# A change to a kernel

A Trainium2 kernel in Tile for eight cores. Each change is traced through the code before it is run; then its result is given, and at the end why.

## The reference

~~~python
import numpy as np
import jax
import jax.numpy as jnp
def _softmax(x, axis=-1):
    return jax.nn.softmax(x, axis=axis)
def _gelu(x):
    return jax.nn.gelu(x, approximate=True)
def _silu(x):
    return jax.nn.silu(x)
def _sigmoid(x):
    return jax.nn.sigmoid(x)
def _layernorm(x, axis=-1, eps=1e-05):
    m = jnp.mean(x, axis=axis, keepdims=True)
    v = jnp.var(x, axis=axis, keepdims=True)
    return (x - m) / jnp.sqrt(v + eps)
def _scatter_add(tgt, idx, src, axis=0):
    return tgt.at[idx].add(src)
def _segment_sum(src, seg, n):
    return jax.ops.segment_sum(src, seg, n)
kernel_name = 'mk_vit_tower_d1_tok_img768_r4_7cfedf'
def setup_float32(seed: int=0):
    np.random.seed(seed)
    _w = jnp.asarray
    def _rec_inputs():
        import jax
        import jax.numpy as jnp
        _rk = jax.random.key(0)
        x = -0.000147625 + 0.999875 * jax.random.normal(jax.random.fold_in(_rk, 1), (64, 12, 224, 224), jnp.float32)
        return x
    x = _rec_inputs()
    def _L0_tok_setup():
        import jax, jax.numpy as jnp
        import numpy as np
        IMG = 224
        PATCH = 16
        EMBED = 192
        C = 12
        B = 64
        key = jax.random.key(0)
        k1, k2 = jax.random.split(key)
        x = jax.random.normal(k1, (B, C, IMG, IMG), dtype=jnp.float32)
        channel_weights = jax.random.normal(k2, (C, EMBED), dtype=jnp.float32)
        return {'x': x, 'channel_weights': channel_weights}
    _L0_tok_all = _L0_tok_setup()
    _L0_tok_in = {k: v for k, v in _L0_tok_all.items() if k in ('channel_weights',)}
    del _L0_tok_all
    def _L0_attn_setup():
        import jax, jax.numpy as jnp
        import numpy as np
        import math
        DIM = 192
        NUM_HEADS = 12
        HEAD_DIM = DIM // NUM_HEADS
        ORDER = 2
        SCALE = HEAD_DIM ** (-0.5)
        key = jax.random.key(0)
        ks = jax.random.split(key, 5)
        B, N, C = (8, 256, DIM)
        x = jax.random.normal(ks[0], (B, N, C), dtype=jnp.float32)
        w_qkv = jax.random.normal(ks[1], (C, 3 * C), dtype=jnp.float32) * C ** (-0.5)
        w_proj = jax.random.normal(ks[2], (C, C), dtype=jnp.float32) * C ** (-0.5)
        b_proj = jax.random.normal(ks[3], (C,), dtype=jnp.float32) * 0.02
        return {'x': x, 'w_qkv': w_qkv, 'w_proj': w_proj, 'b_proj': b_proj}
    _L0_attn_all = _L0_attn_setup()
    _L0_attn_in = {k: v for k, v in _L0_attn_all.items() if k in ('w_qkv', 'w_proj', 'b_proj')}
    del _L0_attn_all
    def _L0_ffn_setup():
        import jax, jax.numpy as jnp
        import numpy as np
        E, C, F, K = (8, 192, 768, 2)
        key = jax.random.key(0)
        k0, k1, k2, k3 = jax.random.split(key, 4)
        B, T = (8, 512)
        return {'x': jax.random.normal(k0, (B, T, C), jnp.float32), 'router_w': jax.random.normal(k1, (E, C), jnp.float32) * 0.02, 'w1': jax.random.normal(k2, (E, C, F), jnp.float32) * 0.02, 'b1': jnp.zeros((E, F), jnp.float32), 'w2': jax.random.normal(k3, (E, F, C), jnp.float32) * 0.02, 'b2': jnp.zeros((E, C), jnp.float32)}
    _L0_ffn_all = _L0_ffn_setup()
    _L0_ffn_in = {k: v for k, v in _L0_ffn_all.items() if k in ('router_w', 'w1', 'b1', 'w2', 'b2')}
    del _L0_ffn_all
    return {'x': x, 'L0_tok_channel_weights': _L0_tok_in['channel_weights'], 'L0_attn_w_qkv': _L0_attn_in['w_qkv'], 'L0_attn_w_proj': _L0_attn_in['w_proj'], 'L0_attn_b_proj': _L0_attn_in['b_proj'], 'L0_ffn_router_w': _L0_ffn_in['router_w'], 'L0_ffn_w1': _L0_ffn_in['w1'], 'L0_ffn_b1': _L0_ffn_in['b1'], 'L0_ffn_w2': _L0_ffn_in['w2'], 'L0_ffn_b2': _L0_ffn_in['b2']}
def reference_float32(x, L0_tok_channel_weights, L0_attn_w_qkv, L0_attn_w_proj, L0_attn_b_proj, L0_ffn_router_w, L0_ffn_w1, L0_ffn_b1, L0_ffn_w2, L0_ffn_b2):
    import jax
    import jax.numpy as jnp
    def _L0_tok_ref(x, channel_weights):
        import jax, jax.numpy as jnp
        import numpy as np
        IMG = 224
        PATCH = 16
        EMBED = 192
        C = 12
        B = 64
        Bb, Cc, H, W = x.shape
        K = PATCH
        n = H // K
        pooled = x.reshape(Bb, Cc, n, K, n, K).sum(axis=(3, 5))
        out = jnp.einsum('bcij,ce->bije', pooled, channel_weights)
        return out.reshape(Bb, n * n, EMBED)
    def _L0_attn_ref(x, w_qkv, w_proj, b_proj):
        import jax, jax.numpy as jnp
        import numpy as np
        import math
        DIM = 192
        NUM_HEADS = 12
        HEAD_DIM = DIM // NUM_HEADS
        ORDER = 2
        SCALE = HEAD_DIM ** (-0.5)
        B, N, C = x.shape
        H, Dh = (NUM_HEADS, HEAD_DIM)
        qkv = (x @ w_qkv).reshape(B, N, 3, H, Dh)
        qkv = jnp.transpose(qkv, (2, 0, 3, 1, 4))
        q, k, v = (qkv[0], qkv[1], qkv[2])
        q = q * SCALE
        qk = jnp.einsum('bhnd,bhmd->bhnm', q, k)
        attn = jnp.ones_like(qk)
        x_power = qk
        for i in range(1, ORDER + 1):
            attn = attn + x_power / math.factorial(i)
            if i < ORDER:
                x_power = x_power * qk
        attn = jax.nn.relu(attn)
        attn = attn / jnp.sum(attn, axis=-1, keepdims=True)
        out = jnp.einsum('bhnm,bhmd->bhnd', attn, v)
        out = jnp.transpose(out, (0, 2, 1, 3)).reshape(B, N, C)
        return out @ w_proj + b_proj
    def _L0_ffn_ref(x, router_w, w1, b1, w2, b2):
        import jax, jax.numpy as jnp
        import numpy as np
        E, C, F, K = (8, 192, 768, 2)
        B, T, Cc = x.shape
        flat = x.reshape(-1, Cc)
        logits = flat @ router_w.T
        probs = jax.nn.softmax(logits.astype(jnp.float32), axis=-1)
        top_w, top_i = jax.lax.top_k(probs, K)
        top_w = (top_w / top_w.sum(-1, keepdims=True)).astype(x.dtype)
        out = jnp.zeros_like(flat)
        for e in range(E):
            w_e = jnp.sum(top_w * (top_i == e), axis=-1)[:, None]
            h = jax.nn.gelu(flat @ w1[e] + b1[e], approximate=False)
            out = out + w_e * (h @ w2[e] + b2[e])
        return out.reshape(B, T, Cc)
    h = _L0_tok_ref(x, L0_tok_channel_weights)
    h = h + _L0_attn_ref(_layernorm(h, axis=-1), L0_attn_w_qkv, L0_attn_w_proj, L0_attn_b_proj)
    h = h + _L0_ffn_ref(_layernorm(h, axis=-1), L0_ffn_router_w, L0_ffn_w1, L0_ffn_b1, L0_ffn_w2, L0_ffn_b2)
    return h
_drawn_inputs = setup_float32
def setup_float32(seed=0):
    import zlib
    import numpy as np
    out = dict(_drawn_inputs(seed))
    spreads = {'L0_ffn_b1': (0.0, 0.8), 'L0_ffn_b2': (0.0, 2.0)}
    factors = {'L0_attn_w_qkv': 8.0,
     'L0_attn_w_proj': 8.0,
     'L0_attn_b_proj': 172.344,
     'L0_ffn_router_w': 8.0,
     'L0_ffn_w1': 8.0,
     'L0_ffn_w2': 8.0}
    for name, (base, spread) in spreads.items():
        noise = np.random.default_rng([zlib.crc32(name.encode()), seed]).standard_normal(out[name].shape)
        drawn = base * np.exp(spread * noise) if base else spread * noise
        out[name] = jnp.asarray(drawn.astype(out[name].dtype))
    for name, factor in factors.items():
        out[name] = (out[name] * factor).astype(out[name].dtype)
    return out
def setup_inputs():
    return {k: jnp.asarray(v).astype(jnp.bfloat16) for k, v in setup_float32(0).items()}
def reference(**inputs):
    out = reference_float32(**{k: v.astype(jnp.float32) for k, v in inputs.items()})
    return jax.tree.map(lambda v: v.astype(jnp.bfloat16), out)
~~~

## The kernel

This version passes the check below.

~~~python
from contextlib import ExitStack
import ml_dtypes
import numpy as np
import concourse.bass as bass
import concourse.tile as tile
from concourse import mybir
from concourse.libnrt import PhysicalAddress, get_dma_mask_from_physical, logical_to_physical_core_id
F32 = mybir.dt.float32
BF = mybir.dt.bfloat16
U32 = mybir.dt.uint32
I32 = mybir.dt.int32
ALU = mybir.AluOpType
ACTF = mybir.ActivationFunctionType
AX = mybir.AxisListType
EARLY = (4, 6)
LAG = 12
SKEW = 6
FIRST = 13
START = tuple(SKEW * i for i in range(8))
NB = 8
P = 98
NH, D, C = 12, 16, 192
E, FF = 8, 768
NS = 3
ND = 6
NX = 14
NT = E * NS + ND + NX
CAP = 13 * 128
ROW = 97
NTOK = 2 * P * NB
WS = 1536
def input_shard_spec():
    return {"x": (("core_a", "core_b", "hbm"), None, None, None)}
def _consts():
    bf = np.zeros((128, 128 + 98 + 128 + 128 + 14 + 14 + 6 + 384 + 85), np.float32)
    bf[:, 0:128] = np.eye(128)
    bf[:98, 128:226] = np.triu(np.ones((98, 98)), 1)
    bf[:, 226:354] = 1.0
    bf[0, 354:482] = 1.0
    p = np.arange(128)
    bf[:112, 482:496] = p[:112, None] // 8 == np.arange(14)[None]
    bf[:112, 496:503] = p[:112, None] // 16 == np.arange(7)[None]
    bf[16:, 503:510] = p[16:, None] // 16 == 1 + np.arange(7)[None]
    bf[:96, 510:516] = p[:96, None] // 16 == np.arange(6)[None]
    bf[12, 516 + 12:900:32] = 1.0
    bf[np.arange(13), 900 + 72 + np.arange(13)] = 1.0
    f = np.zeros((128, 108), np.float32)
    p = np.arange(128)[:, None]
    f[:, 43:51] = np.arange(8)
    f[:, 51:59] = np.arange(8) * CAP
    f[:, 59:72] = np.arange(13) * 128
    f[:, 72:92] = np.arange(20)
    f[:, 104] = np.arange(128)
    f[:, 105] = 1e-5
    f[:, 106] = np.e
    ids = np.zeros((128, NB * 4 + NT + E * NS), np.int32)
    for b in range(NB):
        for u in range(2):
            for k in range(2):
                ids[:98, b * 4 + u * 2 + k] = 2 * (b * 196 + 2 * np.arange(98) + u) + k
    spare = 2 * NTOK + np.arange(128)[:, None] + 128 * np.arange(NT + E * NS)[None]
    ids[:, NB * 4:] = spare
    return bf.astype(ml_dtypes.bfloat16), f, ids
def kernel(tc, ins, outs):
    nc = tc.nc
    out = outs[0]
    x = ins["x"]
    cw = ins["L0_tok_channel_weights"]
    wqkv, wproj, bproj = ins["L0_attn_w_qkv"], ins["L0_attn_w_proj"], ins["L0_attn_b_proj"]
    rw, w1, b1, w2, b2 = (ins["L0_ffn_" + n] for n in ("router_w", "w1", "b1", "w2", "b2"))
    Xd = nc.dram_tensor("xdisp", [E * CAP, ROW], U32, kind="Internal")
    Yd = nc.dram_tensor("ydisp", [2 * NTOK + 128 * (NT + E * NS), C], BF, kind="Internal")
    xsc, ysc, early = [], [], []
    cb, cf, ci = _consts()
    cb_d, cf_d, ci_d = nc.inline_tensor(cb, "cst_b"), nc.inline_tensor(cf, "cst_f"), nc.inline_tensor(ci, "cst_i")
    const = tc.sbuf_pool(name="const", bufs=1)
    with const as cp:
        cbt = cp.tile([128, cb.shape[1]], BF, name="cbt")
        cwb = cp.tile([13, C + 8], BF, name="cwb")
        nc.scalar.dma_start(out=cbt[:], in_=cb_d[:, :])
        nc.scalar.dma_start(out=cwb[0:12, 0:C], in_=cw[:, :])
        nc.scalar.dma_start(out=cwb[12:13, 0:C], in_=bproj[:].unsqueeze(0))
        rwt_s = cp.tile([8, C], BF, name="rwt_s")
        nc.scalar.dma_start(out=rwt_s[:], in_=rw[:, :])
        wq_s = cp.tile([96, 2, 576], BF, name="wq_s")
        nc.scalar.dma_start(out=wq_s[:], in_=wqkv[:, :].rearrange("(e p) n -> p e n", e=2))
        wp_s = cp.tile([96, 2, C + 8], BF, name="wp_s")
        nc.scalar.dma_start(out=wp_s[:, :, 0:C], in_=wproj[:, :].rearrange("(e p) n -> p e n", e=2))
        cft = cp.tile([128, cf.shape[1]], F32, name="cft")
        nc.scalar.dma_start(out=cft[:], in_=cf_d[:, :])
        Agt = cp.tile([13, 3, 128], BF, name="Agt")
        nc.scalar.dma_start(out=Agt[:], in_=cb_d[0:13, 516:900].rearrange("p (g m) -> p g m", g=3))
        cit = cp.tile([128, ci.shape[1]], I32, name="cit")
        nc.scalar.dma_start(out=cit[:], in_=ci_d[:, :])
        spare = []
        for j in range(ND + NX):
            spare.append(cp.tile([128, 1], I32, name=f"spare{j}")[:].bitcast(U32))
            nc.gpsimd.tensor_copy(spare[j].bitcast(I32), cit[:, NB * 4 + j:NB * 4 + j + 1])
        ident, ltri, ones, sel0 = cbt[:, 0:128], cbt[:, 128:226], cbt[:, 226:354], cbt[:, 354:482]
        ind1, indw, mask6 = cbt[0:112, 482:496], cbt[:, 496:510].rearrange("p (v j) -> p v j", v=2), cbt[0:96, 510:516]
        iota8, ecap, iota13, iota20, iotap = (
            cft[:, 43:51], cft[:, 51:59], cft[:, 59:72], cft[:, 72:92], cft[:, 104:105])
        epst, etile = cft[:P, 105:106], cft[:P, 106:107]
        W1 = cp.tile([97, E, WS], BF, name="W1")
        W2 = cp.tile([128, E, WS], BF, name="W2")
        b2b = cp.tile([128, E, C], BF, name="b2b")
        h2 = cp.tile([P, NB, 2, C], F32, name="h2")
        gates = cp.tile([P, NB, 2, 2], F32, name="gates")
        gdl = cp.tile([P, NB, 2], F32, name="gdl")
        NR = 3
        Vp = [cp.tile([P, 2, 4, 32], BF, name=f"Vp{i}") for i in range(NR)]
        phs = [cp.tile([128, 228], BF, name=f"ph{i}") for i in range(NR)]
        pTs = [cp.tile([12, 2, P], BF, name=f"pT{i}") for i in range(2)]
        ats = [cp.tile([P, 2, 160], BF, name=f"at{i}") for i in range(5)]
        PT = [[cp.tile([P, 4 * 392 + 32], BF, name=f"P{i}{g}") for g in range(3)] for i in range(NR)]
        xgT = [cp.tile([97, 2, 128], BF, name=f"xgT{i}") for i in range(3)]
        kbd = cp.tile([96, 2, 6, 32], BF, name="kbd")
        Ss = [cp.tile([P, 8], BF, name=f"S{i}") for i in range(NB + 1)]
        nc.vector.memset(Ss[0][:], 0.0)
        rows_of = cp.tile([128, 8], F32, name="rows_of")
        nc.gpsimd.memset(kbd[:], 0.0)
        for i in range(5):
            nc.gpsimd.memset(ats[i][:, :, 156:160], 1.0)
        for i in range(NR):
            nc.gpsimd.memset(Vp[i][:], 0.0)
            nc.gpsimd.memset(Vp[i][:, :, :, 12:13], 1.0)
            nc.gpsimd.memset(phs[i][:, 196:228], 0.0)
            for g in range(3):
                nc.gpsimd.memset(PT[i][g][:, 1568:1600], 0.0)
        for i in range(3):
            nc.gpsimd.memset(xgT[i][96:97, :, :], 1.0)
        for e in range(E):
            nc.gpsimd.memset(W2[:, e, 1152:1344], 0.0)
        W1f = W1[:].rearrange("p e f -> p (e f)")
        W2f = W2[:].rearrange("p e f -> p (e f)")
        clamp = "the table clamps the expert to 0..7 and the offset to the dispatched rows"
        RT = E * CAP - 128
        ntile, gate_steps = [0], {}
        def make_gates(ys):
            eb = cp.tile([P, 1], F32, name="eb")
            nc.gpsimd.tensor_scalar(out=eb[:], in0=ys[:P, 0:1], scalar1=float(np.float32(np.e)), scalar2=float(np.float32(np.e)), op0=ALU.min, op1=ALU.max)
            nc.gpsimd.tensor_tensor(out=gdl[:], in0=eb[:].unsqueeze(2).to_broadcast([P, NB, 2]), in1=gdl[:], op=ALU.pow)
        def finish_gates(ys):
            one = cp.tile([P, 1], F32, name="one")
            nc.vector.tensor_scalar(out=one[:], in0=ys[:P, 0:1], scalar1=1.0, scalar2=1.0, op0=ALU.min, op1=ALU.max)
            nc.vector.tensor_scalar(out=gates[:, :, :, 0], in0=gdl[:], scalar1=one[:, 0:1], scalar2=None, op0=ALU.add)
            nc.vector.reciprocal(gates[:, :, :, 0], gates[:, :, :, 0])
            nc.vector.tensor_tensor(out=gates[:, :, :, 1], in0=gdl[:], in1=gates[:, :, :, 0], op=ALU.mult)
        def table_regs(engine, lo, n, top):
            _, regs = nc.values_load_multi_w_load_instructions(
                ot[0:1, lo:lo + n], engines=[engine], min_val=0, max_val=top, skip_runtime_bounds_check_because=clamp)
            return regs
        def gather(row, mask=None):
            xg32 = eg.tile([128, ROW], U32, tag="xg", name="xg")
            ld = nc.sync.dma_start(out=xg32[:], in_=Xd[row, :])
            ix = xg32[:, 96:97]
            if mask is not None:
                ix = spare[ntile[0]]
                ntile[0] += 1
            return xg32, ix, mask, ld
        def expert_tile(j, gathered, wreg, e, ek, up_of, tp_of, yp_of, late):
            xg32, ix, mask, _ = gathered
            xg = xg32[:].bitcast(BF)
            tp = tp_of(j)
            for h in range(2):
                nc.tensor.transpose(out=tp[:, h, :], in_=xg[:, h * 96:(h + 1) * 96], identity=ident)
            xt = xgT[j % 3]
            nc.vector.tensor_copy(xt[0:96, :, :], tp[:])
            yield
            w1e = W1f[:, bass.ds(wreg, 2 * FF)] if e is None else W1[:, e, :]
            wa = w1e.rearrange("p (t a n r) -> p t a r n", t=2, a=3, r=2)
            hT = ek.tile([128, 6, 128], BF, tag="hT", name="hT", bufs=3)
            up = up_of(j)
            for m in range(6):
                nc.tensor.matmul(up[:, m, :], lhsT=wa[:, 0, m // 2, m % 2, :], rhs=xt[0:97, 0, :], start=True, stop=False)
                nc.tensor.matmul(up[:, m, :], lhsT=wa[0:96, 1, m // 2, m % 2, :], rhs=xt[0:96, 1, :], start=False, stop=True)
            if mask is not None:
                nc.vector.copy_predicated(out=ix, mask=mask, data=xg32[:, 96:97])
            nc.scalar.activation(out=hT[:], in_=up[:], func=ACTF.Gelu)
            yield
            yp = yp_of(j)
            w2e = W2f[:, bass.ds(wreg, 1344)] if e is None else W2[:, e, 0:1344]
            wd = w2e.rearrange("p (m c) -> p m c", c=C)
            ys = ek.tile([128, C], BF, tag="ys", name="ys")
            if e is None:
                nc.tensor.matmul(yp[:], lhsT=sel0, rhs=wd[:, 6, :], start=True, stop=False)
            for m in range(6):
                nc.tensor.matmul(yp[:], lhsT=hT[:, m, :], rhs=wd[:, m, :], start=m == 0 and e is not None, stop=m == 5)
            if e is None:
                nc.vector.tensor_copy(ys[:], yp[:])
            else:
                nc.vector.tensor_tensor(out=ys[:], in0=yp[:], in1=b2b[:, e, :], op=ALU.add)
            if j in gate_steps:
                gate_steps.pop(j)(ys)
            if late is None:
                send(ix, ys)
            else:
                late.append((ix, ys))
        def send(ix, ys):
            sct = nc.gpsimd.indirect_dma_start(
                out=Yd[:, :], out_offset=bass.IndirectOffsetOnAxis(ap=ix[:, 0:1], axis=0),
                in_=ys[:], in_offset=None)
            for o_ in ysc:
                tc.declare_no_dep(sct.ins, o_.ins, reason="rows of distinct pairs")
            ysc.append(sct)
        def run_experts(tiles, ek, up_of, tp_of, yp_of, ahead=8, late=None):
            flow, todo, gq, j = [], list(tiles), [], 0
            while todo or gq or flow:
                while todo and len(gq) < ahead:
                    g_, wreg, e = todo.pop(0)
                    gq.append((g_ if len(g_) == 4 else gather(*g_), wreg, e))
                if gq:
                    flow.append(expert_tile(j, *gq.pop(0), ek, up_of, tp_of, yp_of, late))
                    j += 1
                for g_ in flow[::-1]:
                    try:
                        next(g_)
                    except StopIteration:
                        flow.remove(g_)
                yield
        with tc.sbuf_pool(name="ek", bufs=16) as ek, \
                tc.sbuf_pool(name="eg", bufs=24) as eg, \
                tc.psum_pool(name="ppp", bufs=1) as ppp, \
                tc.psum_pool(name="mp", bufs=3) as mp, \
                ExitStack() as four:
          scp = four.enter_context(tc.psum_pool(name="scp", bufs=1))
          pooled = ppp.tile([128, 512], F32, name="pooled")
          scores = scp.tile([128, 4, 512], F32, name="scores")
          def up_of(j):
            return upp.tile([128, 6, 128], F32, tag="up", name="up")
          def early_tp(j):
            return pooled[0:96, 0:128].bitcast(BF).rearrange("p (h n) -> p h n", h=2)
          def early_yp(j):
            return mp.tile([128, C], F32, tag="m", name="yp")
          with tc.sbuf_pool(name="xp", bufs=6) as xp, \
                tc.sbuf_pool(name="wk", bufs=3) as wk, \
                tc.sbuf_pool(name="su", bufs=1) as su:
            Gw = cp.tile([12, 36], BF, name="Gw")
            zt = su.tile([128, E * NS * ROW], U32, name="zt")
            nc.gpsimd.memset(zt[:], 0)
            nc.gpsimd.tensor_copy(zt[:].rearrange("p (s w) -> p s w", w=ROW)[:, :, 96].bitcast(I32), cit[:, NB * 4 + NT:])
            wpj = cp.tile([85, 2, C + 8], BF, name="wpj")
            def fold_weights():
                def centred(src, n, name):
                    st = su.tile([n, 6], F32, name=name + "st")
                    mv = su.tile([n, 2], F32, name=name + "mv")
                    dst = su.tile([n, C], BF, name=name)
                    nc.vector.bn_stats(out=st[:], in_=src)
                    nc.vector.bn_aggr(out=mv[:], in_=st[:])
                    nc.vector.tensor_scalar(out=dst[:], in0=src, scalar1=mv[:, 0:1], scalar2=None, op0=ALU.subtract)
                    return dst
                cwc = centred(cwb[0:13, 0:C], 13, "cwc")
                rwc = centred(rwt_s[:], 8, "rwc")
                cps_ = mp.tile([96, 2, 3, 16], BF, tag="m", name="cTps")
                for e in range(2):
                    ch = slice(e * 96, e * 96 + 96)
                    nc.tensor.transpose(out=cps_[:, e, 0, 0:13], in_=cwb[0:13, ch], identity=ident[:13, :13])
                    nc.tensor.transpose(out=cps_[:, e, 1, 0:13], in_=cwc[:, ch], identity=ident[:13, :13])
                    nc.tensor.transpose(out=cps_[:, e, 2, 0:8], in_=rwc[:, ch], identity=ident[:8, :8])
                cT = su.tile([96, 2, 3, 16], BF, name="cT")
                nc.vector.tensor_copy(cT[:, :, 0:2, 0:13], cps_[:, :, 0:2, 0:13])
                nc.vector.tensor_copy(cT[:, :, 2, 0:8], cps_[:, :, 2, 0:8])
                gps = mp.tile([12, 12], F32, tag="m", name="gps")
                for e in range(2):
                    nc.tensor.matmul(gps[:], lhsT=cT[:, e, 1, 0:12], rhs=cT[:, e, 1, 0:12], start=e == 0, stop=e == 1)
                nc.vector.tensor_copy(Gw[:, 0:12], ident[0:12, 0:12])
                nc.vector.tensor_scalar(out=Gw[:, 12:24], in0=gps[:], scalar1=1.0 / C, scalar2=None, op0=ALU.mult)
                nc.vector.scalar_tensor_tensor(out=Gw[:, 24:36], in0=gps[:], scalar=1.0 / C, in1=Gw[:, 12:24],
                                               op0=ALU.mult, op1=ALU.subtract)
                yield
                qkv = mp.tile([96, 6, 12], F32, tag="m", name="qkvps")
                for i in range(6):
                    for e in range(2):
                        nc.tensor.matmul(qkv[:, i, :], lhsT=wq_s[:, e, 96 * i:96 * i + 96], rhs=cT[:, e, 1, 0:12],
                                         start=e == 0, stop=e == 1)
                qT = su.tile([96, 2, 12], BF, name="qT")
                nc.vector.tensor_scalar(out=qT[:], in0=qkv[:, 0:2, :], scalar1=0.25, scalar2=None, op0=ALU.mult)
                vbd = su.tile([96, 2, 85], BF, name="vbd")
                nc.vector.memset(vbd[:, :, 72:85], 0.0)
                mk = mask6.unsqueeze(2).to_broadcast([96, 6, 12])
                for e in range(2):
                    nc.vector.tensor_tensor(out=kbd[:, e, :, 0:12], in0=qkv[:, 2 + e, :].unsqueeze(1).to_broadcast([96, 6, 12]),
                                            in1=mk, op=ALU.mult)
                for e in range(2):
                    nc.vector.tensor_tensor(out=vbd[:, e, 0:72].rearrange("p (h c) -> p h c", h=6), in0=qkv[:, 4 + e, :].unsqueeze(1).to_broadcast([96, 6, 12]),
                                            in1=mk, op=ALU.mult)
                aps = mp.tile([12, 2, 6, 32], F32, tag="m", name="aps")
                for e in range(2):
                    nc.tensor.matmul(aps[:, e].rearrange("p h c -> p (h c)"), lhsT=qT[:, e, :],
                                     rhs=kbd[:, e].rearrange("p h c -> p (h c)"), start=True, stop=True)
                nc.vector.tensor_copy(Agt[0:12].rearrange("p g (s c) -> p (g s) c", c=32)[:, :, 0:12],
                                      aps[:].rearrange("p e h c -> p (e h) c")[:, :, 0:12])
                yield
                wtp = mp.tile([96, 2, 2, 96], BF, tag="m", name="wtp")
                for k in range(2):
                    for e in range(2):
                        nc.tensor.transpose(out=wtp[:, k, e, :], in_=wp_s[:, e, 96 * k:96 * k + 96], identity=ident[:96, :96])
                wpT = su.tile([96, 2, 2, 96], BF, name="wpT")
                nc.scalar.activation(out=wpT[:], in_=wtp[:], func=ACTF.Copy)
                rps = mp.tile([96, 3, 8], F32, tag="m", name="rps")
                for e in range(2):
                    for k in range(2):
                        nc.tensor.matmul(rps[:, e, :], lhsT=wpT[:, k, e, :], rhs=cT[:, k, 2, 0:8], start=k == 0, stop=k == 1)
                for k in range(2):
                    nc.tensor.matmul(rps[0:13, 2, :], lhsT=cT[:, k, 0, 0:13], rhs=cT[:, k, 2, 0:8], start=k == 0, stop=k == 1)
                nc.vector.tensor_copy(wp_s[:, :, C:C + 8], rps[:, 0:2, :])
                nc.vector.tensor_copy(cwb[:, C:C + 8], rps[0:13, 2, :])
                mps = mp.tile([85, 2, C + 8], F32, tag="m", name="mps")
                for e in range(2):
                    nc.tensor.matmul(mps[:, e, :], lhsT=vbd[:, e], rhs=wp_s[:, e, :], start=True, stop=e == 0)
                nc.tensor.matmul(mps[:, 1, :], lhsT=cbt[0:13, 900:985], rhs=cwb[:], start=False, stop=True)
                nc.vector.tensor_copy(wpj[:], mps[:])
            def transpose_tokens(src_of, dst):
                pt_ = mp.tile([85, 2, 196], BF, tag="m", name="tps")
                for u in range(2):
                    for e in range(2):
                        nc.tensor.transpose(out=pt_[:, e, u * P:(u + 1) * P], in_=src_of(u, e),
                                            identity=ident[:P, :P])
                nc.scalar.activation(out=dst, in_=pt_[:], func=ACTF.Copy)
            def load_image(b):
                xts = []
                for hf in range(2):
                    xt = xp.tile([112, 6, 2, 224], BF, tag="x", name="xt")
                    nc.sync.dma_start(out=xt[:], in_=x[b, 6 * hf:6 * hf + 6].rearrange("c (p r) w -> p c r w", r=2))
                    xts.append(xt)
                if b == 2:
                    nc.sync.dma_start(out=Xd[:, :].rearrange("(e c) w -> e (c w)", e=E)[:, 0:128 * NS * ROW]
                                      .rearrange("e (p w) -> p e w", p=128),
                                      in_=zt[:].rearrange("p (e w) -> p e w", e=E))
                load_experts(b)
                return xts
            def image(b):
                xts = load_image(b)
                qp = pooled[:, 0:336].rearrange("p (v i c) -> p v i c", v=2, i=14)
                for c in range(12):
                    for v in range(2):
                        for r in range(2):
                            nc.tensor.matmul(qp[:, v, :, c], lhsT=xts[c // 6][:, c % 6, r, 96 * v:96 * v + 128], rhs=ind1,
                                             start=r == 0, stop=r == 1)
                    if c == 5:
                        yield
                qs = wk.tile([128, 2, 14, 12], BF, tag="qs", name="qs")
                nc.vector.tensor_copy(qs[:], qp)
                yield
                yield
                yield
                pp = mp.tile([12, 14, 14], F32, tag="m", name="pp")
                for i in range(14):
                    for v in range(2):
                        nc.tensor.matmul(pp[:, i, 7 * v:7 * v + 7], lhsT=qs[:, v, i, :], rhs=indw[:, v, :], start=True, stop=True)
                pT = pTs[b % 2]
                nc.vector.tensor_copy(pT[0:12, :, :], pp[:].rearrange("p i j -> p (i j)").rearrange("p (n u) -> p u n", u=2))
                yield
                yield
                tk = mp.tile([P, 2, 36], F32, tag="m", name="tk")
                for u in range(2):
                    nc.tensor.matmul(tk[:, u, :], lhsT=pT[0:12, u, :], rhs=Gw[:], start=True, stop=True)
                ts_ = wk.tile([P, 2, 36], F32, tag="ts", name="ts")
                nc.vector.tensor_copy(ts_[:], tk[:])
                pr = wk.tile([P, 2, 2, 12], F32, tag="pr", name="pr")
                nc.vector.tensor_tensor(out=pr[:], in0=ts_[:, :, 12:36].rearrange("p u (v c) -> p u v c", v=2),
                                        in1=ts_[:, :, 0:12].unsqueeze(2).to_broadcast([P, 2, 2, 12]), op=ALU.mult)
                rs = wk.tile([P, 2], F32, tag="rs", name="rs")
                nc.vector.tensor_reduce(out=rs[:], in_=pr[:].rearrange("p u v c -> p u (v c)"), axis=AX.X, op=ALU.add)
                nc.scalar.activation(out=rs[:], in_=rs[:], func=ACTF.Sqrt, bias=epst, scale=1.0)
                nc.vector.reciprocal(rs[:], rs[:])
                vp = Vp[b % NR]
                for u in range(2):
                    nc.vector.tensor_scalar(out=vp[:, u, :, 0:12], in0=ts_[:, u, 0:12].unsqueeze(1).to_broadcast([P, 4, 12]),
                                            scalar1=rs[:, u:u + 1], scalar2=None, op0=ALU.mult)
                vs_ = wk.tile([P, 13], BF, tag="vs_", name="vs_", bufs=5)
                nc.gpsimd.tensor_tensor(out=vs_[:], in0=vp[:, 0, 0, 0:13], in1=vp[:, 1, 0, 0:13], op=ALU.add)
                at = ats[b % 5]
                nc.gpsimd.tensor_copy(at[:, :, 144:156], ts_[:, :, 0:12])
                yield
                yield
                yield
                yield
                vT = mp.tile([128, 2, P], BF, tag="m", name="vT")
                for u in range(2):
                    nc.tensor.transpose(out=vT[:, u, :], in_=vp[:, u].rearrange("p s c -> p (s c)"), identity=ident[:P, :P])
                ph = phs[b % NR]
                nc.vector.tensor_copy(ph[:, 0:196], vT[:].rearrange("p u n -> p (u n)"))
                yield
                bq = wk.tile([128, 3, 196], BF, tag="bq", name="bq")
                b0 = mp.tile([128, 2, 196], F32, tag="m", name="b0")
                b1_ = mp.tile([128, 196], F32, tag="m", name="b1_")
                for g in range(3):
                    nc.tensor.matmul(b0[:, g, :] if g < 2 else b1_[:], lhsT=Agt[:, g, :], rhs=ph[0:13, 0:196], start=True, stop=True)
                nc.vector.tensor_copy(bq[:, 0:2, :], b0[:])
                nc.scalar.activation(out=bq[:, 2, :], in_=b1_[:], func=ACTF.Copy)
                yield
                yield
                pts = PT[b % NR]
                for g in range(3):
                    for kt in range(2):
                        half = scores[:, :, kt * 256:kt * 256 + 196]
                        for s in range(4):
                            nc.tensor.matmul(half[:, s, :], lhsT=ph[32 * s:32 * s + 32, kt * P:kt * P + 128],
                                             rhs=bq[32 * s:32 * s + 32, g, :], start=True, stop=True)
                        nc.scalar.activation(out=pts[g][:, 784 * kt:784 * kt + 784].rearrange("p (s n) -> p s n", s=4),
                                             in_=half[:P], func=ACTF.Square)
                        yield
                yield
                av = mp.tile([128, 2, 156], F32, tag="m", name="av")
                vo = [vp[:, kt].rearrange("p s c -> p (s c)")[:, 0:13] for kt in range(2)]
                nc.tensor.matmul(av[:].rearrange("p u (h d) -> p (u h) d", d=13), lhsT=ones[:P, :],
                                 rhs=vs_[:].unsqueeze(1).to_broadcast([P, 2 * NH, 13]),
                                 start=True, stop=False, skip_group_check=True)
                for u in range(2):
                    for h in range(NH):
                        for kt in range(2):
                            nc.tensor.matmul(av[:, u, h * 13:(h + 1) * 13],
                                             lhsT=pts[h // 4][:, kt * 784 + (h % 4) * 196 + u * P:kt * 784 + (h % 4) * 196 + u * P + 128],
                                             rhs=vo[kt], start=False, stop=(h == NH - 1 and kt == 1),
                                             skip_group_check=True)
                    if u == 0:
                        yield
                avv = av[:P].rearrange("p u (h d) -> p (u h) d", d=13)
                rec = wk.tile([P, 24], F32, tag="rec", name="rec")
                nc.vector.reciprocal(rec[:], avv[:, :, 12])
                nc.vector.tensor_tensor(out=at[:, :, 0:144].rearrange("p u (h d) -> p u h d", h=NH),
                                        in0=avv[:, :, 0:12].rearrange("p (u h) d -> p u h d", u=2),
                                        in1=rec[:].rearrange("p (u h) -> p u h", u=2).unsqueeze(3).to_broadcast([P, 2, NH, 12]), op=ALU.mult)
                yield
                yield
                aT = wk.tile([85, 2, 196], BF, tag="aT", name="aT")
                transpose_tokens(lambda u, e: at[:, u, e * 72:e * 72 + 85], aT[:])
                yield
                yield
                yield
                pj = mp.tile([P, 2, C + 8], F32, tag="m", name="pj")
                for u in range(2):
                    for e, k in ((0, 72), (1, 85)):
                        nc.tensor.matmul(pj[:, u, :], lhsT=aT[0:k, e, u * P:(u + 1) * P], rhs=wpj[0:k, e, :], start=e == 0, stop=e == 1)
                lg = pj[:, :, C:C + 8]
                xw32 = wk.tile([P, 2, 2, ROW], U32, tag="xw", name="xw")
                xw = xw32[:].bitcast(BF)
                mx = wk.tile([P, 2, 8], F32, tag="mx", name="mx")
                ix = wk.tile([P, 2, 8], U32, tag="ix", name="ix")
                for u in range(2):
                    nc.vector.max(out=mx[:, u, :], in_=lg[:, u, :])
                    nc.vector.max_index(out=ix[:, u, :], in_max=mx[:, u, :], in_values=lg[:, u, :])
                ef = wk.tile([P, 2, 2], F32, tag="ef", name="ef")
                nc.vector.tensor_copy(ef[:], ix[:, :, 0:2])
                oh = wk.tile([P, 4, 8], F32, tag="oh", name="oh")
                nc.vector.tensor_tensor(out=oh[:], in0=iota8[:P, :].unsqueeze(1).to_broadcast([P, 4, 8]),
                                        in1=ef[:].rearrange("p u k -> p (u k)").unsqueeze(2).to_broadcast([P, 4, 8]),
                                        op=ALU.is_equal)
                oc = wk.tile([P, 2, 8], BF, tag="oc", name="oc")
                ohv = oh[:].rearrange("p (u k) e -> p u k e", k=2)
                nc.vector.tensor_tensor(out=oc[:], in0=ohv[:, :, 0, :], in1=ohv[:, :, 1, :], op=ALU.add)
                S = Ss[b]
                nc.vector.tensor_tensor(out=Ss[b + 1][:], in0=S[:], in1=oc[:, 0, :], op=ALU.add)
                nc.vector.tensor_tensor(out=Ss[b + 1][:], in0=Ss[b + 1][:], in1=oc[:, 1, :], op=ALU.add)
                st = wk.tile([P, 2, 6], F32, tag="st", name="st")
                mv = wk.tile([P, 2, 2], F32, tag="mv", name="mv")
                rs2 = wk.tile([P, 2], F32, tag="rs2", name="rs2")
                for u in range(2):
                    nc.vector.bn_stats(out=st[:, u, :], in_=pj[:, u, 0:C])
                    nc.vector.bn_aggr(out=mv[:, u, :], in_=st[:, u, :])
                if b < 6:
                    nc.scalar.activation(out=rs2[:], in_=mv[:, :, 1], func=ACTF.Sqrt, bias=epst, scale=1.0)
                    nc.vector.reciprocal(rs2[:], rs2[:])
                else:
                    nc.vector.tensor_scalar(out=rs2[:], in0=mv[:, :, 1], scalar1=1e-5, scalar2=None, op0=ALU.add)
                    var, t2 = wk.tile([P, 2], F32, tag="var", name="var"), wk.tile([P, 2], F32, tag="t2", name="t2")
                    nc.vector.tensor_copy(var[:], rs2[:])
                    nc.vector.tensor_scalar(out=t2[:].bitcast(I32), in0=var[:].bitcast(I32), scalar1=1, scalar2=None,
                                            op0=ALU.logical_shift_right)
                    nc.vector.tensor_scalar(out=rs2[:].bitcast(I32), in0=t2[:].bitcast(I32), scalar1=-1.0,
                                            scalar2=float(0x5f3759df), op0=ALU.mult, op1=ALU.add)
                    for _ in range(3):
                        nc.vector.tensor_tensor(out=t2[:], in0=rs2[:], in1=rs2[:], op=ALU.mult)
                        nc.vector.scalar_tensor_tensor(out=t2[:], in0=t2[:], scalar=-0.5, in1=var[:], op0=ALU.mult, op1=ALU.mult)
                        nc.vector.scalar_tensor_tensor(out=rs2[:], in0=t2[:], scalar=1.5, in1=rs2[:], op0=ALU.add, op1=ALU.mult)
                nc.scalar.activation(out=h2[:, b, :, :], in_=pj[:, :, 0:C], func=ACTF.Copy)
                for u in range(2):
                    nc.vector.tensor_scalar(out=xw[:, u, 0, 0:C], in0=pj[:, u, 0:C], scalar1=mv[:, u, 0:1],
                                            scalar2=rs2[:, u:u + 1], op0=ALU.subtract, op1=ALU.mult)
                nc.gpsimd.tensor_copy(xw32[:, :, :, 96].bitcast(I32),
                                      cit[:P, b * 4:b * 4 + 4].rearrange("p (u k) -> p u k", u=2))
                nc.gpsimd.tensor_copy(xw[:, :, 1, 0:C], xw[:, :, 0, 0:C])
                for _ in range(4 if b == NB - 1 else 5):
                    yield
                rk = mp.tile([P, 2, 8], F32, tag="m", name="rk")
                nc.tensor.matmul(rk[:, 0, :], lhsT=ltri[:P, :P], rhs=oc[:, 0, :], start=True, stop=False)
                nc.tensor.matmul(rk[:, 0, :], lhsT=ones[:P, :P], rhs=S[:], start=False, stop=True)
                nc.tensor.matmul(rk[:, 1, :], lhsT=ltri[:P, :P], rhs=oc[:, 1, :], start=True, stop=False)
                nc.tensor.matmul(rk[:, 1, :], lhsT=ones[:P, :P], rhs=oc[:, 0, :], start=False, stop=False)
                nc.tensor.matmul(rk[:, 1, :], lhsT=ones[:P, :P], rhs=S[:], start=False, stop=True)
                if b == NB - 1:
                    cps = mp.tile([128, 8], F32, tag="m", name="cps")
                    nc.tensor.matmul(cps[:], lhsT=ones[:P, :128], rhs=Ss[NB][:], start=True, stop=True)
                    nc.vector.tensor_copy(rows_of[:], cps[:])
                if b + 1 in EARLY:
                    top = 128.0 * (1 + EARLY.index(b + 1))
                    cb5 = mp.tile([P, 8], F32, tag="m", name="cb5")
                    nc.tensor.matmul(cb5[:], lhsT=ones[:P, :P], rhs=Ss[b + 1][:], start=True, stop=True)
                    gap = wk.tile([P, 8], F32, tag="gap", name="gap")
                    nc.vector.tensor_scalar(out=gap[:], in0=cb5[:], scalar1=-1.0, scalar2=top, op0=ALU.mult, op1=ALU.add)
                    nc.vector.scalar_tensor_tensor(out=gap[:], in0=gap[:], scalar=0.0, in1=ident[:P, 0:1].to_broadcast([P, 8]),
                                                   op0=ALU.max, op1=ALU.mult)
                    nc.vector.tensor_tensor(out=Ss[b + 1][:], in0=Ss[b + 1][:], in1=gap[:], op=ALU.add)
                rr = wk.tile([P, 2, 8], F32, tag="rr", name="rr")
                nc.vector.tensor_tensor(out=rr[:], in0=rk[:], in1=ecap[:P, :].unsqueeze(1).to_broadcast([P, 2, 8]), op=ALU.add)
                pm = wk.tile([P, 2, 2, 8], F32, tag="pm", name="pm")
                nc.vector.tensor_tensor(out=pm[:], in0=ohv, in1=rr[:].unsqueeze(2).to_broadcast([P, 2, 2, 8]), op=ALU.mult)
                posi = wk.tile([P, 4], U32, tag="posi", name="posi")
                pos = wk.tile([P, 4], F32, tag="pos", name="pos")
                nc.vector.tensor_reduce(out=pos[:], in_=pm[:].rearrange("p u k e -> p (u k) e"), axis=AX.X, op=ALU.add)
                nc.vector.tensor_copy(posi[:], pos[:])
                for k in range(2):
                    for u in range(2):
                        j = u * 2 + k
                        sct = nc.gpsimd.indirect_dma_start(
                            out=Xd[:, :], out_offset=bass.IndirectOffsetOnAxis(ap=posi[:, j:j + 1], axis=0),
                            in_=xw32[:, u, k, :], in_offset=None)
                        for o_ in xsc + early:
                            tc.declare_no_dep(sct.ins, o_.ins, reason="rows of distinct slots")
                        xsc.append(sct)
                nc.gpsimd.tensor_tensor(out=gdl[:, b, :], in0=mx[:, :, 1], in1=mx[:, :, 0], op=ALU.subtract)
                nc.gpsimd.tensor_tensor(out=gdl[:, b, :], in0=gdl[:, b, :], in1=rs2[:], op=ALU.mult)
            def load_experts(b):
                if b == 3:
                    nc.sync.dma_start(out=W1[0:96, :, 0:FF], in_=w1[:, 0:96, :].rearrange("e c f -> c e f"))
                elif b == 4:
                    nc.sync.dma_start(out=W1[96:97, :, 0:FF], in_=b1[:, :].unsqueeze(0))
                    nc.sync.dma_start(out=W1[0:96, :, FF:2 * FF], in_=w1[:, 96:192, :].rearrange("e c f -> c e f"))
                elif b >= 5:
                    m2 = b - 5
                    nc.sync.dma_start(
                        out=W2[:, :, m2 * 384:(m2 + 1) * 384],
                        in_=w2[:, m2 * 256:(m2 + 1) * 256, :].rearrange("e (p r) c -> p e (r c)", r=2))
                if b == 7:
                    nc.sync.dma_start(out=W2[0:1, :, 1152:1344], in_=b2[:, :].unsqueeze(0))
                    nc.sync.dma_start(out=b2b[:], in_=b2[:, :].unsqueeze(0).to_broadcast([128, E, C]))
            fold = fold_weights()
            flow = []
            nxt, tick = 0, 0
            upp, late = None, []
            ready, pend, active, count = [], [], [], [0]
            def tiles_step():
                if pend:
                    g_, e = pend.pop(0)
                    active.append(expert_tile(count[0], g_, None, e, ek, up_of, early_tp, early_yp, late))
                    count[0] += 1
                for g_ in active[::-1]:
                    try:
                        next(g_)
                    except StopIteration:
                        active.remove(g_)
            with tc.manual_schedule(engines={mybir.EngineType.PE, mybir.EngineType.Pool}):
                while nxt < NB or flow:
                    if nxt < NB and tick >= START[nxt]:
                        flow.append([0, image(nxt), nxt])
                        nxt += 1
                    if tick in (START[-1] + 24, START[-1] + 26):
                        for _ in range(min(3, len(late))):
                            send(*late.pop(0))
                    for f_ in sorted(flow, key=lambda f_: not FIRST <= f_[0] < FIRST + 6):
                        try:
                            next(f_[1])
                            f_[0] += 1
                        except StopIteration:
                            flow.remove(f_)
                            if f_[2] + 1 in EARLY:
                                t = EARLY.index(f_[2] + 1)
                                rows_ = [slice(e * CAP + 128 * t, e * CAP + 128 * t + 128) for e in range(E)]
                                got = [gather(r_) for r_ in rows_]
                                early.extend(g_[3] for g_ in got)
                                ready.append((tick + LAG, [(got[e], e) for e in range(E)]))
                    if ready and tick >= ready[0][0]:
                        pend.extend(ready.pop(0)[1])
                    if tick == START[-1] + FIRST + 6:
                        four.close()
                        upp = four.enter_context(tc.psum_pool(name="upp", bufs=2))
                    if upp is not None:
                        tiles_step()
                    if tick in (1, 6, 11):
                        next(fold, None)
                    tick += 1
                while ready:
                    pend.extend(ready.pop(0)[1])
                while pend or active:
                    while late:
                        send(*late.pop(0))
                    tiles_step()
                while late:
                    send(*late.pop(0))
            tb = cp.tile([128, 8 * 8 + 24 + 80 + 20 * 8 * 3 + 20 * 12], F32, name="tb")
            o = [0]
            def tt(*shape):
                n = int(np.prod(shape))
                ap = tb[:, o[0]:o[0] + n]
                o[0] += n
                return ap.rearrange("p (a b) -> p a b", b=shape[1]) if len(shape) == 2 else ap
            NJ = ND + NX
            cnt, dcnt, ntl, tend, zer, cmp_ = tt(8), tt(8), tt(8), tt(8), tt(8), tt(8)
            nc.vector.tensor_copy(cnt, rows_of[:])
            nc.vector.memset(zer, 0.0)
            gt = tt(8, 13 - NS)
            nc.vector.tensor_tensor(out=gt, in0=cnt.unsqueeze(2).to_broadcast([128, 8, 13 - NS]),
                                    in1=iota13[:, NS:13].unsqueeze(1).to_broadcast([128, 8, 13 - NS]), op=ALU.is_gt)
            nc.vector.tensor_reduce(out=ntl, in_=gt, axis=AX.X, op=ALU.add)
            nc.vector.tensor_tensor_scan(out=tend, data0=ntl, data1=zer, initial=0.0, op0=ALU.add, op1=ALU.add)
            nc.vector.tensor_tensor(out=dcnt[:, 0:7], in0=cnt[:, 1:8], in1=cnt[:, 0:7], op=ALU.subtract)
            nc.vector.tensor_scalar(out=dcnt[:, 7:8], in0=cnt[:, 7:8], scalar1=-1.0, scalar2=None, op0=ALU.mult)
            G, Gn, Gd = tt(NJ, 8), tt(NJ, 8), tt(NJ, 8)
            nc.vector.tensor_tensor(out=G, in0=iota20.unsqueeze(2).to_broadcast([128, NJ, 8]),
                                    in1=tend.unsqueeze(1).to_broadcast([128, NJ, 8]), op=ALU.is_ge)
            nc.vector.tensor_tensor(out=Gn, in0=G, in1=ntl.unsqueeze(1).to_broadcast([128, NJ, 8]), op=ALU.mult)
            nc.vector.tensor_tensor(out=Gd, in0=G, in1=dcnt.unsqueeze(1).to_broadcast([128, NJ, 8]), op=ALU.mult)
            ej, ts, nd = tt(NJ), tt(NJ), tt(NJ)
            nc.vector.tensor_reduce(out=ej, in_=G, axis=AX.X, op=ALU.add)
            nc.vector.tensor_reduce(out=ts, in_=Gn, axis=AX.X, op=ALU.add)
            nc.vector.tensor_reduce(out=nd, in_=Gd, axis=AX.X, op=ALU.add)
            kj, off = tt(NJ), tt(NJ)
            nc.vector.tensor_tensor(out=kj, in0=iota20, in1=ts, op=ALU.subtract)
            vm = cp.tile([128, NJ], U32, name="vm")
            cj, hi, lb, va, vb = tt(NJ), tt(NJ), tt(NJ), tt(NJ), tt(NJ)
            nc.vector.tensor_scalar(out=cj, in0=nd, scalar1=cnt[:, 0:1], scalar2=None, op0=ALU.add)
            nc.vector.tensor_scalar(out=ej, in0=ej, scalar1=7.0, scalar2=None, op0=ALU.min)
            nc.vector.tensor_scalar(out=kj, in0=kj, scalar1=float(12 - NS), scalar2=float(NS), op0=ALU.min, op1=ALU.add)
            nc.vector.tensor_scalar(out=kj, in0=kj, scalar1=128.0, scalar2=None, op0=ALU.mult)
            nc.vector.tensor_scalar(out=off, in0=cj, scalar1=-128.0, scalar2=0.0, op0=ALU.add, op1=ALU.max)
            nc.vector.tensor_tensor(out=off, in0=off, in1=kj, op=ALU.min)
            nc.vector.tensor_tensor(out=hi, in0=cj, in1=off, op=ALU.subtract)
            nc.vector.tensor_tensor(out=lb, in0=kj, in1=off, op=ALU.subtract)
            ot = cp.tile([128, 2 * NJ + 1], I32, name="ot")
            nc.vector.scalar_tensor_tensor(out=ot[:, 0:NJ], in0=ej, scalar=float(CAP), in1=off, op0=ALU.mult, op1=ALU.add)
            nc.vector.tensor_scalar(out=ot[:, NJ:2 * NJ], in0=ej, scalar1=float(WS), scalar2=None, op0=ALU.mult)
            nc.vector.tensor_copy(ot[:, 2 * NJ:2 * NJ + 1], tend[:, 7:8])
            nc.vector.tensor_tensor(out=va, in0=hi, in1=iotap.to_broadcast([128, NJ]), op=ALU.is_gt)
            nc.vector.tensor_tensor(out=vb, in0=lb, in1=iotap.to_broadcast([128, NJ]), op=ALU.is_le)
            nc.vector.tensor_tensor(out=vm[:], in0=va, in1=vb, op=ALU.mult)
          rows = table_regs(mybir.EngineType.SP, 0, ND, RT)
          wofs = table_regs(mybir.EngineType.PE, NJ, ND, (E - 1) * WS)
          bank = [mp.tile([128, 512], F32, tag="m", name="bank") for _ in range(3)]
          def tp_of(j):
            return (pooled if j % 2 else bank[2])[0:96, 0:128].bitcast(BF).rearrange("p (h n) -> p h n", h=2)
          def yp_of(j):
            return bank[j % 2][:, 0:C]
          tiles = [((slice(e * CAP + 128 * t, e * CAP + 128 * t + 128),), None, e) for e in range(E) for t in range(len(EARLY), NS)]
          dyn = [((bass.ds(rows[j], 128), vm[:, j:j + 1]), wofs[j], None) for j in range(ND)]
          order = tiles[:4]
          for j in range(ND):
            order += [dyn[j]] + tiles[4 + j:5 + j]
          gate_steps.update({2: make_gates, 7: finish_gates})
          with tc.manual_schedule(engines={mybir.EngineType.PE}):
            for _ in run_experts(order, ek, up_of, tp_of, yp_of):
                pass
        ovf = nc.values_load(ot[0:1, 2 * NJ:2 * NJ + 1], min_val=0, max_val=NJ,
                             skip_runtime_bounds_check_because="a sum of eight tile counts")
        with tc.If(ovf > ND):
            rows = table_regs(mybir.EngineType.SP, ND, NX, RT)
            wofs = table_regs(mybir.EngineType.PE, NJ + ND, NX, (E - 1) * WS)
            with tc.sbuf_pool(name="xk", bufs=4) as ek, \
                    tc.sbuf_pool(name="xg", bufs=10) as eg, \
                    tc.psum_pool(name="xu", bufs=2) as upp, \
                    tc.psum_pool(name="xt", bufs=2) as tpp, \
                    tc.psum_pool(name="xy", bufs=2) as ypp, \
                    tc.manual_schedule(engines={mybir.EngineType.PE}):
                more = [((bass.ds(rows[j], 128), vm[:, ND + j:ND + j + 1]), wofs[j], None) for j in range(NX)]
                for _ in run_experts(more, ek, lambda j: upp.tile([128, 6, 128], F32, tag="up", name="up"),
                                     lambda j: tpp.tile([96, 2, 128], BF, tag="t", name="tp"),
                                     lambda j: ypp.tile([128, C], F32, tag="y", name="yp"), ahead=6):
                    pass
        with tc.sbuf_pool(name="fin", bufs=1) as fp:
            NC_ = 8
            BC = NB // NC_
            every = fp.tile([P, NC_, 7, BC, 2 * C], BF, name="every")
            fins = [fp.tile([P, BC, 2, C], BF, name=f"fin{i}") for i in range(NC_)]
            Yv = Yd[0:2 * NTOK, :].rearrange("(b p u k) c -> p b u k c", b=NB, u=2, k=2)
            for b in range(NB):
                yt = fp.tile([P, 2, 2, C], BF, name=f"yt{b}")
                nc.sync.dma_start(out=yt[:], in_=Yv[:, b])
                for u in range(2):
                    tmp = fp.tile([P, C], F32, name=f"tmp{b}{u}")
                    nc.vector.scalar_tensor_tensor(out=tmp[:], in0=yt[:, u, 0, :], scalar=gates[:, b, u, 0:1],
                                                   in1=h2[:, b, u, :], op0=ALU.mult, op1=ALU.add)
                    nc.vector.scalar_tensor_tensor(out=fins[b // BC][:, b % BC, u, :], in0=yt[:, u, 1, :],
                                                   scalar=gates[:, b, u, 1:2], in1=tmp[:], op0=ALU.mult, op1=ALU.add)
            og = out[:, :, :].rearrange("(r b) (p u) e -> p r b (u e)", r=8, u=2)
            fvs = [f_[:].rearrange("p b u c -> p b (u c)") for f_ in fins]
            with tc.collective(replica_groups=[list(range(8))], shared_outs=[every[:]], sems=NC_) as cc:
                recvs = cc.sems
                for arm in tc.SwitchCoreId([mybir.EngineType.Pool, mybir.EngineType.SP]):
                    r = arm.logical % 8
                    base = arm.logical - r
                    p0 = PhysicalAddress.from_phys(logical_to_physical_core_id(base, arm.node_id_4), node_id=arm.node_id_4)
                    if r == 0:
                        cc.wait_entry_barrier(synchronizes=[every[:]])
                        tot = 0
                        for s in range(1, 8):
                            mk = get_dma_mask_from_physical(logical_to_physical_core_id(base + s, arm.node_id_4), p0.phys)
                            tot += bin(mk).count("1")
                        for c in range(NC_):
                            bs = slice(c * BC, (c + 1) * BC)
                            nc.sync.dma_start(out=og[:, 0, bs], in_=fvs[c])
                            cc.wait_inc(recvs[c], tot, acquire=[every[:, c]])
                            nc.sync.dma_start(out=og[:, 1:8, bs], in_=every[:, c])
                    else:
                        mk = get_dma_mask_from_physical(arm.pa.phys, p0.phys)
                        for c in range(NC_):
                            cc.remote_dma(every[:, c, r - 1], fvs[c], remote_sem=recvs[c], pid=p0.pnc, routing_id=p0.rid, dma_engine_mask=mk)
~~~

## The check

Each version is built for the chip and then run in the instruction-level simulator with its race detector on. The run must end, and the outputs must be finite and agree with the reference within bounds. A version can fail by a data race, a semaphore race, a deadlock, NaN or inf, wrong values, a read of memory that it has not written, or a refusal by the build. The simulator fills memory that was never written with NaN and refuses most reads of bytes that still belong to an earlier tile. Tile gives a tile its slot at its first write; tiles of one tag take their slots in the order in which the code first writes them, while other ready work may be reordered; a deadlock over slots is found when the kernel is built.

## Change 1, to the kernel above

~~~diff
--- before.py
+++ after.py
@@ -22,8 +22,8 @@
 NH, D, C = 12, 16, 192
 E, FF = 8, 768
 NS = 3
-ND = 6
-NX = 14
+ND = 2
+NX = 18
 NT = E * NS + ND + NX
 CAP = 13 * 128
 ROW = 97
@@ -646,6 +646,7 @@
           order = tiles[:4]
           for j in range(ND):
             order += [dyn[j]] + tiles[4 + j:5 + j]
+          order += tiles[4 + ND:]
           gate_steps.update({2: make_gates, 7: finish_gates})
           with tc.manual_schedule(engines={mybir.EngineType.PE}):
             for _ in run_experts(order, ek, up_of, tp_of, yp_of):
~~~

### Trace

1. Hunk 1: `ND` 6→2 and `NX` 14→18. These size `NT`, `spare`, `NJ`, `vm`, `ot`, the two register tables, the dynamic tile lists and the `ovf > ND` branch. Hunk 2: `order += tiles[4 + ND:]` appends static tiles to the PE order. No pool, tag or shape of a tile is edited.

2. Sizes. `NT = 24 + 2 + 18 = 44`, formerly 24 + 6 + 14 = 44. `NJ = 20`, matching `iota20` (`cft[:, 72:92]`) and the 20 in `tb`. `ot` stays `[128, 41]`, `ids` stays 32 + 44 + 24 = 100 columns, and `Yd` is unchanged.

3. Is every static tile run once? `tiles` holds 8 entries (`t` in range(2, 3)). Order: tiles 0..3, dyn0, tile 4, dyn1, tile 5, then `tiles[6:]`, which is 6 and 7. That is 10 entries, none doubled. Without hunk 2, tiles 6 and 7 would be lost; with it, the static coverage is complete.

4. `gate_steps` keys 2 and 7: position 2 is tile 2 and position 7 is tile 5, both below 10. `make_gates` writes `gdl` at j = 2, and `finish_gates` reads it at j = 7. Both pops occur in the main run, so the branch, whose j restarts at 0, finds an empty dict.

5. Table slices. Main: rows `ot[0:2]`, weights `ot[20:22]`. Branch: `table_regs(SP, ND, NX)` reads `ot[2:20]`, `table_regs(PE, NJ + ND, NX)` reads `ot[22:40]`. Masks are `vm[:, 0]`, `vm[:, 1]`, then `vm[:, 2 + j]` up to 19. Row, weight and mask of each branch trip refer to the same list index: first 2, middle 11, last 19.

6. Is the branch now live? A core has 1568 tokens, 3136 pairs, a mean of 392 per expert against 384 static rows, so more than two overflow tiles is likely on many cores. The count depends on data; the verdict must therefore cover a taken branch.

7. Branch rows: are unwritten `Xd` bytes gathered? `zt` zeroes 384 rows per expert. An active tile has `kj` ≥ 384, and `off = min(max(cj-128, 0), kj)`. With cj = 400, off = 272, hi = 128, lb = 112: rows 272..399, all zeroed or scattered, and only partitions 112..127 are valid. Inactive indices have ej clamped to 7, cj = 0, off = 0, hi = 0: zeroed rows, and `vm` all zero. No NaN row is reachable.

8. Scatter destinations. `ntile` runs 0..1 in the main run and 2..19 in the branch, and `spare` has 20 entries initialised from `cit` columns 32..51. `copy_predicated` replaces only valid partitions; the others hold distinct spare rows beyond `2 * NTOK`. Thus the `declare_no_dep` between sends still concerns disjoint `Yd` rows.

9. Can the final read find missing `Yd` rows? Tiles 0 and 1 run always, and 2..19 when `ovf > 2`. If ovf ≤ 2, the skipped tiles are inactive. All overflow pairs are written in either case.

10. Branch slots. `xg` has 10 buffers; `ahead=6` plus about three tiles in flow gives 9. With 18 trips the rotation is only longer. `hT` 3 and `ys` 4 rotate in order. PSUM: `up` is 3072 bytes, two banks each, two buffers, plus 2 + 2 banks: 8 of 8. The outer PSUM pools have been left by then. Tile orders the reused `xgT` buffers, and no cycle over slots shows.

11. Main slots. Ten orders with `ahead=8` use fewer `eg` tiles than before. `yp_of` alternates `bank[0]` and `bank[1]`, and `tp_of` alternates `bank[2]` and `pooled` for j = 0..9. Static and dynamic PE code paths are separate per tile: a dynamic tile starts with the `sel0` bias matmul and a static one adds `b2b`. The Trainium skill's PSUM page says a first matmul's flag clears bits over a bank; each yp bank holds one group at a time, so the accumulation closes.

12. Registers: the branch loads 18 values on each of SP and PE instead of 14. Does that exceed the register supply? The Trainium skill does not say how many there are; no printed line shows a limit. The remaining uncertainty lies here and in the newly executed branch.

13. Collective: core 0 may arrive at a different time from the others, since branches differ per core. `wait_entry_barrier` and the `recvs[c]` waits count increments, not times, and `tot` is independent of ND.

14. The riskiest new access is the executed branch gather of `Xd[bass.ds(rows[j], 128)]`; the `off` clamp and `vm` close it. The finding is a slower but complete computation, so the forecast is a pass.

Verdict before the run: it passes the check (chance of passing: 85 in 100).

### Result

The version passed the check.

## Why change 1 passed

A near version produced NaN or inf:

~~~text
concourse.bass_interp.WorkerFailure: Worker process crashed during simulation: 1 (exit code 1), 2 (exit code 1), 3 (exit code 1), 4 (exit code 1), 5 (exit code 1), 6 (exit code 1), 7 (exit code 1), 8 (exit code 1)
Worker 1 raised bass_rust.NonfiniteError: ydisp has 4224 nan elements, 5.612244897959184%
(The other workers' errors are in this exception's `raised`, and on stderr.)
~~~

From that version to this one:

~~~diff
--- before.py
+++ after.py
@@ -647,4 +647,5 @@
           for j in range(ND):
             order += [dyn[j]] + tiles[4 + j:5 + j]
+          order += tiles[4 + ND:]
           gate_steps.update({2: make_gates, 7: finish_gates})
           with tc.manual_schedule(engines={mybir.EngineType.PE}):
~~~

The likeliest break is static coverage. `tiles` holds 8 entries. `order` takes `tiles[:4]`, and the loop `for j in range(ND)` adds `dyn[j]` and at most one static entry per trip. With `ND = 6` the slices `tiles[4 + j:5 + j]` reach entries 4..7, and the last two trips add no static entry. That protected the original kernel. With `ND = 2` only entries 4 and 5 are added, so `order += tiles[4 + ND:]` must bring 6 and 7, the third blocks of experts 6 and 7.

The near version lacks exactly that line. Its pairs in those blocks are never sent to `Yd`. The message fits the final read of one `yt`: 98 × 2 × 2 × 192 = 75264 elements, of which 4224 are 5.612 %, or 22 whole rows of 192. The message does not name the image or the experts; experts 6 and 7 are likely, from the code.

The deciding rule comes from the code and the message: every dispatched pair must have one `send`, because `Yd` starts as NaN. The overflow split stays consistent: `ot[0:2]` and `ot[2:20]` for rows, `ot[20:22]` and `ot[22:40]` for weights, and 2 + 18 = 20 spare index columns.

On a chip. No chip run of this version is shown, and a pass in the simulator leaves that open.

The trace in hindsight. Step 3 decided it: it counted 10 orders and said that tiles 6 and 7 would otherwise be lost, as the near version shows. Step 10 is false in "gives 9": when a gather is added there are at most 6 waiting tiles and 2 unfinished ones, and the older of those two has already issued its last read of `xg32`, the `copy_predicated`. In code order at most 7 of the 10 `xg` buffers still have a read to come. Step 6's "likely on many cores" is a guess about data, and the pass does not show that the branch was taken. Step 14's "slower" is not run: no time is given. The result settles step 12's doubt about registers, since the build accepted 18 per engine in the branch.

To carry over. When a count that also paces the interleaving of another list is reduced, enumerate that list's entries to the end: each static tile must still run once, and the tables split at that count must still meet without a gap.
